# A change to a kernel

A Trainium2 kernel in raw Bass. Each change is traced through the code before it is run; then its result is given, and at the end why.

## The inputs

From the reference program:

~~~python
kernel_name = 'mk_xattn_seq_d1_seqx_r4_2f29ba'
~~~

The reference program's inputs, by name, type and shape:

~~~text
x: float32 [8, 256, 512]
ctx_2048: float32 [8, 256, 512]
L0_xattn_ln1_w: float32 [512]
L0_xattn_ln1_b: float32 [512]
L0_xattn_ln2_w: float32 [512]
L0_xattn_ln2_b: float32 [512]
L0_xattn_maa_x: float32 [512]
L0_xattn_maa_w1: float32 [512, 160]
L0_xattn_maa_w2: float32 [5, 32, 512]
L0_xattn_maa_stack: float32 [5, 512]
L0_xattn_time_decay: float32 [512]
L0_xattn_decay_w1: float32 [512, 64]
L0_xattn_decay_w2: float32 [64, 512]
L0_xattn_faaaa: float32 [32, 16]
L0_xattn_Wr: float32 [512, 512]
L0_xattn_Wk: float32 [512, 512]
L0_xattn_Wv: float32 [512, 512]
L0_xattn_Wg: float32 [512, 512]
L0_xattn_Wo: float32 [512, 512]
L0_xattn_gn_w: float32 [512]
L0_xattn_gn_b: float32 [512]
L0_xattn_ffn_maa_k: float32 [512]
L0_xattn_ffn_maa_r: float32 [512]
L0_xattn_ffn_Wk: float32 [512, 512]
L0_xattn_ffn_Wr: float32 [512, 512]
L0_xattn_ffn_Wv: float32 [512, 512]
~~~

## The kernel

This version passes the check below. Parts that the changes do not touch are left out, as marked.

~~~python
from contextlib import ExitStack
import numpy as np
import concourse.bass as bass
from concourse import mybir
ALU = mybir.AluOpType
ACT = mybir.ActivationFunctionType
AX = mybir.AxisListType
F32 = mybir.dt.float32
B, L, E, H = 8, 256, 512, 32
S = E // H
P = 128
C = E // P
T = L // P
HP = P // S
LORA, NMIX, DEC = 32, 5, 64
EPS = 1e-5
PAIRS = B // 2 - 1
(LN1_W, LN1_B, LN2_W, LN2_B, MAA_X, MAA_STACK, TIME_DECAY, FAAAA, GN_W, GN_B, FFN_MAA_K, FFN_MAA_R,
 PREV_ATT, PREV_FFN, NCOLS) = (0, 1, 2, 3, 4, 5, 10, 11, 12, 13, 14, 15, 16, 16 + B, 16 + 2 * B)
MIXES = (1, 0, 2, 3, 4)
DIRECT = ((0, 0, 4), (1, 0, 4), (2, 0, 4), (4, 0, 2), (4, 2, 2), (8, 0, 1), (8, 1, 1), (8, 2, 1), (8, 3, 1))
ND = len(DIRECT)
LEVELS = (16, 32, 64, 128)
STATE = tuple((m, tuple((c, i) for c in range(C) for i in range(L // (2 * m)))[4 * k:4 * k + 4])
              for m in LEVELS for k in range(C * L // (8 * m)))
# ... lines 26 to 43 stand in the diff
    shape[axis] = n
    return ap.broadcast_to(shape)
def wkv_kernel(nc, x, cols, s0, w1, w2a, w2b, dw1, dw2, wk, wv, wr, wg, wo, fk, fr, fv, ident, headmask, tokmask, out):
    with ExitStack() as ctx:
        def sb(name, shape):
            return ctx.enter_context(nc.sbuf_tensor(name, shape, F32))
        def sem(name):
            return ctx.enter_context(nc.semaphore(name))
        cols_s = sb("cols_s", [P, C, NCOLS])
        s0_s = sb("s0_s", [P, B, C, S])
# ... lines 54 to 57 left out
        w1_s = sb("w1_s", [P, C, NMIX * LORA])
# ... lines 59 to 62 left out
        big = {n: sb(n + "_s", [P, C, E]) for n in ("wk", "wv", "wr", "wg", "wo", "fk", "fr", "fv")}
        pause = sb("pause", [P, 1])
        eps_s = sb("eps_s", [P, T * H])
        half_s = sb("half_s", [P, T * H])
# ... lines 67 to 78 left out
        rT, kT, vT, wT, gT = (sb(n, [P, 2, C * L]) for n in ("rT", "kT", "vT", "wT", "gT"))
# ... lines 80 to 82 left out
        vtok = sb("vtok", [P, T, E])
        kexp = sb("kexp", [P, 4, T, E])
        sring = sb("sring", [P, 4, 512])
        s0bd = sb("s0bd", [P, C, HP, S])
        gsum = sb("gsum", [P, T * H])
        gvar = sb("gvar", [P, T * H])
        gve = sb("gve", [P, T * H])
        grs = sb("grs", [P, T * H])
        cen = vtok
        x1 = tot[:, :].rearrange("p (t e) -> p t e", t=T)
        st2 = sb("st2", [P, T, 6])
        mv2 = sb("mv2", [P, T, 2])
# ... lines 95 to 102 stand in the diff
        kk = xk
        rr = kexp[:, 2, :, :]
        sq = rr
        yb = kexp[:, 3, :, :].rearrange("p t e -> p (t e)").rearrange("p (c l) -> p c l", c=C)
        sx2 = yb
        outt = kexp[:, 3, :, :]
        FA, FB, BA, BB = (ctx.enter_context(nc.psum_tensor(n, [P, 1024], F32)) for n in ("FA", "FB", "BA", "BB"))
        c_loaded = sem("c_loaded")
        w_loaded = {n: sem(n + "_loaded") for n in
                    ("w1", "w2", "dw", "wk", "wv", "wr", "wg", "wo", "fk", "fr", "fv")}
        x_loaded = [sem("x_loaded0"), sem("x_loaded1")]
        half_ready = sem("half_ready")
        u_ready = sem("u_ready")
        names = (
            "st1_ready mv1_ready ve1_ready rs1_ready xhat_ready xhatT_ready xnT_ready sx_ready xin_ready lora_ready "
            "th_ready m2_ready mixm_ready mix_ready dech_ready dec1_ready dec2_ready wexp_ready w_ready "
# ... lines 119 to 125 stand in the diff
        def blocks(ap, m):
            return ap.rearrange("p (n two m) -> p n two m", two=2, m=m)
        def totals(m):
            at = sum(C * L // q for q in (2, 4, 8, 16, 32, 64, 128) if q < m)
            return tot[:, at:at + C * L // m]
        block = ctx.enter_context(nc.Block())
        def walk(eng, steps):
            def run(front, back):
                for name in SCHEDULE:
                    which = front if name[0] == "f" else back
                    if name in steps and which is not None:
                        steps[name](*which)
            run((0, 0, 0), None)
            run((1, 1, 0), (0, 0, 0))
            with eng.Fori(0, PAIRS) as j:
# ... lines 141 to 146 stand in the diff
        def _(sp):
            def load_x(b, par):
                sp.dma_start(xt[:, par], x[b].rearrange("(t p) e -> p t e", p=P)).then_inc(x_loaded[par], 16)
            load_x(0, 0)
            for dst, src in ((cols_s, cols), (ident_s, ident), (hm_s, headmask), (tm_s, tokmask), (s0_s, s0)):
                sp.dma_start(dst[:], src).then_inc(c_loaded, 16)
            sp.dma_start(w1_s[:], w1).then_inc(w_loaded["w1"], 16)
# ... lines 154 to 158 left out
            for n, src in (("wk", wk), ("wv", wv), ("wr", wr), ("wg", wg), ("wo", wo), ("fr", fr), ("fk", fk),
                           ("fv", fv)):
                sp.dma_start(big[n][:], src).then_inc(w_loaded[n], 16)
            def store(b):
                sp.wait_ge(s_["out_ready"], b + 1)
                sp.dma_start(out[b].rearrange("(t p) e -> p t e", p=P), outt).then_inc(s_["stored"], 16)
            def reload(b, par):
                sp.wait_ge(s_["x1_ready"], b - 1)
# ... lines 167 to 174 left out
            reload(B - 1, 1)
            store(B - 3)
            store(B - 2)
            store(B - 1)
            sp.wait_ge(s_["stored"], 16 * B)
        @block.gpsimd
        def _(pool):
            nc.gpsimd.memset(half_s[:], -0.5).then_inc(half_ready, 1)
            nc.gpsimd.memset(eps_s[:], EPS).then_inc(half_ready, 1)
            pool.wait_ge(half_ready, 2)
            pool.wait_ge(c_loaded, 16 * 5)
            for c in range(C):
                nc.gpsimd.tensor_tensor(u_s[:, c, :], hm_s[:], spread(cols_s[:, c, FAAAA:FAAAA + 1], 1, P),
                                        ALU.mult).then_inc(u_ready, 1)
            def inverse_root(mv_ready, mv, ve, ve_ready, rs, rs_ready, b):
                pool.wait_ge(mv_ready, b + 1)
                nc.gpsimd.tensor_tensor(ve[:], mv, eps_s[:, 0:T], ALU.add).then_inc(ve_ready, 1)
                pool.wait_ge(ve_ready, b + 1)
                nc.gpsimd.tensor_tensor(rs[:], ve[:], half_s[:, 0:T], ALU.pow).then_inc(rs_ready, 1)
            def f_stats(b, par, n):
                inverse_root(s_["mv1_ready"], mv1[:, :, 1], ve1, s_["ve1_ready"], rs1, s_["rs1_ready"], b)
            def f_sx(b, par, n):
                pool.wait_ge(s_["xnT_ready"], b + 1)
                if not first(b):
                    pool.wait_ge(s_["mixm_ready"], NMIX * b)
                nc.gpsimd.tensor_tensor(sx[:], xnT[:, :, 0:L], xnT[:, :, 1:L + 1],
                                        ALU.subtract).then_inc(s_["sx_ready"], 1)
            def f_add(j):
                def run(b, par, n):
                    pool.wait_ge(s_["mixm_ready"], NMIX * b + j + 1)
                    slot = xmix[:, j % 3]
                    nc.gpsimd.tensor_tensor(slot, slot, xnT[:, :, 1:L + 1], ALU.add).then_inc(s_["mix_ready"], 1)
                return run
            def b_prod(i):
                m, c0, nc_ = DIRECT[i]
                def run(b, par, n):
# ... lines 211 to 214 left out
                    elif m > 1 and c0 == 0:
                        pool.wait_ge(s_["step_ready"], 7 * b + {2: 1, 4: 2, 8: 3}[m])
                    if i >= 3 or not first(b):
                        pool.wait_ge(s_["score_ready"], ND * b + i - 2)
                    slot = pp[:, i % 3, :]
                    if m == 0:
                        ins = nc.gpsimd.tensor_tensor(slot, r, k, ALU.mult)
                    elif m == 1:
                        ins = nc.gpsimd.tensor_tensor(slot[:, 0:C * L // 2], blocks(r, 1)[:, :, 1, 0],
                                                      blocks(k, 1)[:, :, 0, 0], ALU.mult)
                    else:
                        ins = nc.gpsimd.tensor_tensor(
                            slot.rearrange("p (n i j) -> p n i j", i=m, j=m),
                            spread(blocks(r, m)[:, :, 1, :].unsqueeze(3), 3, m),
                            spread(blocks(k, m)[:, :, 0, :].unsqueeze(2), 2, m), ALU.mult)
                    ins.then_inc(s_["p_ready"], 1)
                return run
            def b_s0bd(b, par, n):
                if not first(b):
                    pool.wait_ge(s_["o_ready"], b)
                nc.gpsimd.tensor_tensor(
                    s0bd[:], spread(s0_s[:, b, :, :].unsqueeze(2), 2, HP),
# ... lines 237 to 247 stand in the diff
            def b_wo(b, par, n):
                inverse_root(s_["mv2_ready"], mv2[:, :, 1], ve2, s_["ve2_ready"], rs2, s_["rs2_ready"], b)
            steps = dict(f_stats=f_stats, f_sx=f_sx, b_s0bd=b_s0bd, b_gn=b_gn, b_wo=b_wo)
            steps.update({f"f_add{j}": f_add(j) for j in range(NMIX)})
            steps.update({f"b_prod{i}": b_prod(i) for i in range(ND)})
            walk(pool, steps)
        @block.tensor
        def _(pe):
            def transpose_tokens(dst, src):
                for t in range(T):
                    for c in range(C):
                        ins = nc.tensor.transpose(dst[:, t * E + c * P:t * E + (c + 1) * P],
                                                  src[:, c * L + t * P:c * L + (t + 1) * P], ident_s[:])
                return ins
            def transpose_channels(dst, src):
                for c in range(C):
                    for t in range(T):
                        ins = nc.tensor.transpose(dst[:, c * L + t * P:c * L + (t + 1) * P],
                                                  src[:, t, c * P:(c + 1) * P], ident_s[:])
                return ins
            def project(dst, weight, src):
                for c in range(C):
                    for q in range(C):
                        ins = nc.tensor.matmul(dst[:, c * L:(c + 1) * L], weight[:, q, c * P:(c + 1) * P],
                                               src[:, q, :], start=(q == 0), stop=(q == C - 1))
                return ins
            def project_tokens(dst, weight, src):
                for t in range(T):
                    for q in range(C):
                        ins = nc.tensor.matmul(dst[:, t * E:(t + 1) * E], src[:, q, t * P:(t + 1) * P],
                                               weight[:, q, :], start=(q == 0), stop=(q == C - 1))
                return ins
            def loaded(name, n=16):
                pe.wait_ge(w_loaded[name], n)
            def f_norm(b, par, n):
                if first(b):
                    pe.wait_ge(c_loaded, 16 * 5)
# ... lines 285 to 290 stand in the diff
                pe.wait_ge(s_["xin_ready"], b + 1)
                if not first(b):
                    pe.wait_ge(s_["g_ready"], b)
                    pe.wait_ge(s_["gate_ready"], b)
                for q in range(C):
                    nc.tensor.matmul(FB[:, 0:L], w1_s[:, q, 0:P], xmix[:, 2, q, :], start=(q == 0), stop=(q == C - 1))
                for q in range(C):
                    ins = nc.tensor.matmul(FB[0:LORA, 512:512 + L], w1_s[:, q, P:P + LORA], xmix[:, 2, q, :],
                                           start=(q == 0), stop=(q == C - 1))
                ins.then_inc(s_["lora_ready"], 1)
            def f_m2(j):
                i = MIXES[j]
                def run(b, par, n):
                    if j == 0:
                        loaded("w2", 32)
                        pe.wait_ge(s_["th_ready"], 2 * b + 2)
                    else:
                        pe.wait_ge(s_["mixm_ready"], NMIX * b + j)
                    for c in range(C):
                        if i < 4:
                            lhs, rhs = w2a_s[32 * i:32 * i + 32, c * P:(c + 1) * P], thA[32 * i:32 * i + 32, :]
                        else:
                            lhs, rhs = w2b_s[:, c * P:(c + 1) * P], thB[:, :]
                        ins = nc.tensor.matmul(FA[:, c * L:(c + 1) * L], lhs, rhs, start=True, stop=True)
                    ins.then_inc(s_["m2_ready"], 1)
                return run
            def f_dec1(b, par, n):
# ... lines 318 to 329 stand in the diff
                ins.then_inc(s_["dec2_ready"], 1)
            def f_proj(read, j, weight, done):
                def run(b, par, n):
                    loaded(weight)
                    pe.wait_ge(s_["mix_ready"], NMIX * b + j + 1)
                    pe.wait_ge(s_[read], b + 1)
                    project(FB, big[weight], xmix[:, j % 3]).then_inc(s_[done], 1)
                return run
            def b_score(i):
                m, c0, nc_ = DIRECT[i]
                dst = BA if i % 2 == 0 else BB
                def run(b, par, n):
# ... lines 342 to 348 stand in the diff
                    else:
                        pe.wait_ge(s_["q_ready"], ND * b + i - 1)
                    slot = pp[:, i % 3, :]
                    if m == 0:
                        for c in range(C):
                            ins = nc.tensor.matmul(dst[:, c * L:(c + 1) * L], u_s[:, c, :], slot[:, c * L:(c + 1) * L],
                                                   start=True, stop=True)
                    else:
                        for h in range(1 if m == 1 else 2):
                            ins = nc.tensor.matmul(dst[:, h * 512:(h + 1) * 512], hm_s[:],
                                                   slot[:, h * 512:(h + 1) * 512], start=True, stop=True)
                    ins.then_inc(s_["score_ready"], 1)
# ... lines 361 to 379 stand in the diff
                    ins.then_inc(s_["ktokT_ready"], 1)
                return run
            def b_kv(q):
                m, pairs = STATE[q]
# ... lines 384 to 389 stand in the diff
                        ins = nc.tensor.matmul(bank[:, j * P:(j + 1) * P],
                                               kexp[:, KEYS_AT[m] + i % per, i // per, c * P:(c + 1) * P],
                                               vtok[:, i // per, c * P:(c + 1) * P], start=True, stop=True)
                    ins.then_inc(s_["kv_ready"], 1)
                return run
            def b_apply(q):
                m, pairs = STATE[q]
                def run(b, par, n):
                    if q == 0:
                        pe.wait_ge(s_["step_ready"], 7 * b + 4)
# ... lines 400 to 402 left out
                    for j, (c, i) in enumerate(pairs):
                        t0 = 2 * m * i + m
                        ins = nc.tensor.matmul(BB[:, c * L + t0:c * L + t0 + m], sring[:, q % 4, j * P:(j + 1) * P],
# ... lines 406 to 410 left out
            def b_s0(b, par, n):
                pe.wait_ge(s_["rstep_ready"], 4 * b + 4)
                pe.wait_ge(s_["s0bd_ready"], b + 1)
                for c in range(C):
                    ins = nc.tensor.matmul(BB[:, c * L:(c + 1) * L],
# ... lines 416 to 419 left out
            def b_att(b, par, n):
                pe.wait_ge(s_["att_ready"], b + 1)
                pe.wait_ge(s_["s_ready"], NS * b + NS)
                transpose_tokens(BA, acc[:, :]).then_inc(s_["attT_ready"], 1)
            def b_gn(b, par, n):
                pe.wait_ge(s_["nrm_ready"], b + 1)
                transpose_channels(BA, cen).then_inc(s_["nrmT_ready"], 1)
            def b_wo(b, par, n):
                loaded("wo")
                pe.wait_ge(s_["y_ready"], b + 1)
                project_tokens(BA, big["wo"], yb).then_inc(s_["wo_ready"], 1)
            def b_norm2(b, par, n):
# ... lines 432 to 448 stand in the diff
                         b_vtok=b_vtok, b_s0=b_s0, b_att=b_att, b_gn=b_gn, b_wo=b_wo, b_norm2=b_norm2,
                         b_ffn=b_ffn, b_out=b_out)
            steps.update({f"f_m2{j}": f_m2(j) for j in range(NMIX)})
            steps.update({f"b_score{i}": b_score(i) for i in range(ND)})
            steps.update({f"b_ktok{m}": b_ktok(l) for l, m in enumerate(LEVELS)})
            steps.update({f"b_kv{q}": b_kv(q) for q in range(NS)})
            steps.update({f"b_apply{q}": b_apply(q) for q in range(NS)})
            walk(pe, steps)
        @block.scalar
        def _(act):
            def col(i):
                return lambda c: cols_s[:, c, i:i + 1]
            def f_norm(b, par, n):
                if first(b):
                    act.wait_ge(c_loaded, 16 * 5)
                else:
                    act.wait_ge(s_["mix_ready"], NMIX * b)
                act.wait_ge(s_["xhatT_ready"], b + 1)
                nc.scalar.activation(xnT[:, :, 0:1], cols_s[:, :, bass.ds(PREV_ATT + b, 1)], ACT.Copy)
                for c in range(C):
                    ins = nc.scalar.activation(xnT[:, c, 1:L + 1], FA[:, c * L:(c + 1) * L], ACT.Identity,
                                               bias=col(LN1_B)(c), scale=col(LN1_W)(c))
                ins.then_inc(s_["xnT_ready"], 1)
            def f_lora(b, par, n):
                act.wait_ge(s_["lora_ready"], b + 1)
                if not first(b):
                    act.wait_ge(s_["m2_ready"], NMIX * b)
                nc.scalar.activation(thA[:], FB[:, 0:L], ACT.Tanh).then_inc(s_["th_ready"], 1)
                ins = nc.scalar.activation(thB[:], FB[0:LORA, 512:512 + L], ACT.Tanh)
                ins.then_inc(s_["th_ready"], 1)
            def f_dec1(b, par, n):
                act.wait_ge(s_["dec1_ready"], b + 1)
                nc.scalar.activation(dech[:], FB[0:DEC, 0:L], ACT.Tanh).then_inc(s_["dech_ready"], 1)
            def f_dec2(b, par, n):
                act.wait_ge(s_["dec2_ready"], b + 1)
                if not first(b):
                    act.wait_ge(s_["o_ready"], b - 1)
                for c in range(C):
                    ins = nc.scalar.activation(wT[:, par, c * L:(c + 1) * L], FB[:, c * L:(c + 1) * L], ACT.Exp,
# ... lines 488 to 490 left out
                nc.scalar.activation(wT[:, par, :], wT[:, par, :], ACT.Exp, scale=-1.0).then_inc(s_["w_ready"], 1)
            def f_proj(done, dst, ready):
                def run(b, par, n):
                    act.wait_ge(s_[done], b + 1)
                    if not first(b):
                        act.wait_ge(s_["o_ready"], b - 1)
                    nc.scalar.copy(dst[:, par, :], FB[:]).then_inc(s_[ready], 1)
                return run
            def f_g(b, par, n):
                act.wait_ge(s_["projg_ready"], b + 1)
                if not first(b):
                    act.wait_ge(s_["y_ready"], b - 1)
# ... lines 503 to 509 stand in the diff
                    act.wait_ge(s_["ktokT_ready"], 4 * b + l + 1)
# ... lines 511 to 523 stand in the diff
                    ins.then_inc(s_["ktok_ready"], 1)
                return run
            def b_att(b, par, n):
                act.wait_ge(s_["cen_ready"], b + 1)
                nc.scalar.activation(sq.rearrange("p t e -> p (t e)"),
                                     cen[:, :, :].rearrange("p t e -> p (t e)"), ACT.Square,
                                     scale=S ** -0.5).then_inc(s_["sq_ready"], 1)
            def b_gn(b, par, n):
                act.wait_ge(s_["nrmT_ready"], b + 1)
                for c in range(C):
                    ins = nc.scalar.activation(yb[:, c, :], BA[:, c * L:(c + 1) * L], ACT.Identity,
                                               bias=col(GN_B)(c), scale=col(GN_W)(c))
                ins.then_inc(s_["y1_ready"], 1)
            def b_norm2(b, par, n):
                act.wait_ge(s_["xhat2T_ready"], b + 1)
                nc.scalar.activation(xn2T[:, :, 0:1], cols_s[:, :, bass.ds(PREV_FFN + b, 1)], ACT.Copy)
                for c in range(C):
                    ins = nc.scalar.activation(xn2T[:, c, 1:L + 1], BA[:, c * L:(c + 1) * L], ACT.Identity,
# ... lines 542 to 555 stand in the diff
                         b_vtok=b_vtok, b_att=b_att, b_gn=b_gn, b_norm2=b_norm2, b_ffn=b_ffn)
            steps.update({f"b_ktok{m}": b_ktok(l) for l, m in enumerate(LEVELS)})
            walk(act, steps)
        @block.vector
        def _(dve):
            def stats(src, st, st_ready, mv, mv_ready, b):
                for t in range(T):
                    ins = nc.vector.bn_stats(st[:, t, :], src[:, t, :])
# ... lines 564 to 569 left out
            def norm(dst, src, mv, rs):
                for t in range(T):
                    ins = nc.vector.tensor_scalar(dst[:, t, :], src[:, t, :], mv[:, t, 0:1], rs[:, t:t + 1],
                                                  ALU.subtract, ALU.mult)
                return ins
            def f_stats(b, par, n):
                dve.wait_ge(x_loaded[par], 16 * n + 16)
                stats(xt[:, par], st1, s_["st1_ready"], mv1, s_["mv1_ready"], b)
            def f_norm(b, par, n):
                dve.wait_ge(s_["rs1_ready"], b + 1)
                if not first(b):
                    dve.wait_ge(s_["xhatT_ready"], b)
                norm(xhat, xt[:, par], mv1, rs1).then_inc(s_["xhat_ready"], 1)
            def f_xin(b, par, n):
                dve.wait_ge(s_["sx_ready"], b + 1)
                if not first(b):
                    dve.wait_ge(s_["projv_ready"], b)
                for c in range(C):
                    ins = nc.vector.scalar_tensor_tensor(out=xmix[:, 2, c, :], in0=sx[:, c, :],
                                                         scalar=cols_s[:, c, MAA_X:MAA_X + 1],
                                                         in1=xnT[:, c, 1:L + 1], op0=ALU.mult, op1=ALU.add)
                ins.then_inc(s_["xin_ready"], 1)
            slot_read = (("projr_ready", 1), ("projg_ready", 1), ("lora_ready", 0), ("dec1_ready", 0), ("projk_ready", 0))
            def f_mix(j):
                def run(b, par, n):
                    dve.wait_ge(s_["m2_ready"], NMIX * b + j + 1)
                    used, behind = slot_read[j]
                    if not (first(b) and behind):
                        dve.wait_ge(s_[used], b + 1 - behind)
                    for c in range(C):
                        at = MAA_STACK + MIXES[j]
                        ins = nc.vector.scalar_tensor_tensor(out=xmix[:, j % 3, c, :],
                                                             in0=FA[:, c * L:(c + 1) * L],
                                                             scalar=cols_s[:, c, at:at + 1], in1=sx[:, c, :],
# ... lines 604 to 610 stand in the diff
            def decay_keys(par, m):
                w = wT[:, par, :] if m == 1 else totals(m)
                k = blocks(kT[:, par, :], m)[:, :, 0, :]
                return nc.vector.tensor_tensor(k, k, spread(blocks(w, 1)[:, :, 1, :], 2, m), ALU.mult)
            def decay_receptances(par, m):
                w = wT[:, par, :] if m == 1 else totals(m)
                r = blocks(rT[:, par, :], m)[:, :, 1, :]
                return nc.vector.tensor_tensor(r, r, spread(blocks(w, 1)[:, :, 0, :], 2, m), ALU.mult)
            def decay_totals(par, m):
                w = wT[:, par, :] if m == 1 else totals(m)
                return nc.vector.tensor_tensor(totals(2 * m), blocks(w, 1)[:, :, 0, 0], blocks(w, 1)[:, :, 1, 0],
                                               ALU.mult)
            def b_step(m):
                last = max(i for i, piece in enumerate(DIRECT) if piece[0] == m)
                def run(b, par, n):
                    dve.wait_ge(s_["p_ready"], ND * b + last + 1)
                    if m == 1:
                        dve.wait_ge(s_["w_ready"], b + 1)
                        if not first(b):
                            dve.wait_ge(s_["out_ready"], b)
                    else:
                        dve.wait_ge(s_["step_ready"], 7 * b + m.bit_length() - 1)
                    decay_totals(par, m)
                    decay_keys(par, m)
                    decay_receptances(par, m).then_inc(s_["step_ready"], 1)
                return run
            def b_sum(i):
                m, c0, nc_ = DIRECT[i]
                src = BA if i % 2 == 0 else BB
                cl = slice(c0 * L, (c0 + nc_) * L)
                def run(b, par, n):
                    if m == 0:
                        dve.wait_ge(s_["v_ready"], b + 1)
                        dve.wait_ge(s_["score_ready"], ND * b + 1)
                        if not first(b):
# ... lines 646 to 651 stand in the diff
                    if m == 1:
                        nc.vector.tensor_tensor(qb[:, 0:512], src[:, 0:512], v.rearrange("p n m -> p (n m)"),
                                                ALU.mult).then_inc(s_["q_ready"], 1)
                        dve.wait_ge(s_["q_ready"], ND * b + i + 1)
                        add = qb[:, 0:512]
                    else:
                        nc.vector.tensor_tensor(qb.rearrange("p (n i j) -> p n i j", i=m, j=m),
                                                src[:].rearrange("p (n i j) -> p n i j", i=m, j=m),
                                                spread(v.unsqueeze(2), 2, m), ALU.mult).then_inc(s_["q_ready"], 1)
                        dve.wait_ge(s_["q_ready"], ND * b + i + 1)
                        add = qs[:, 0:1024 // m]
                        nc.vector.tensor_reduce(add, qb.rearrange("p (n j) -> p n j", j=m), AX.X,
                                                ALU.add).then_inc(s_["qs_ready"], 1)
                        dve.wait_ge(s_["qs_ready"], (ND - 2) * b + i - 1)
                    nc.vector.tensor_tensor(a, a, add.rearrange("p (n m) -> p n m", m=m),
                                            ALU.add).then_inc(s_["acc_ready"], 1)
                    dve.wait_ge(s_["acc_ready"], (ND - 1) * b + i)
                return run
            def b_ktok(l):
                m = LEVELS[l]
                def run(b, par, n):
                    if m == P:
                        return
                    dve.wait_ge(s_["step_ready"], 7 * b + 4 + l)
                    dve.wait_ge(s_["ktokT_ready"], 4 * b + l + 1)
                    decay_totals(par, m)
                    decay_keys(par, m).then_inc(s_["step_ready"], 1)
                return run
# ... lines 680 to 685 stand in the diff
                                            BA[:, q % 2 * 512:q % 2 * 512 + 512].rearrange("p (n k) -> p n k", k=P),
                                            spread(hm_s[:, :].unsqueeze(1), 1, 4),
                                            ALU.mult).then_inc(s_["s_ready"], 1)
                return run
            def b_rstep(l):
                m = LEVELS[l]
                last = max(q for q in range(NS) if STATE[q][0] == m)
                def run(b, par, n):
                    dve.wait_ge(s_["applied"], NS * b + last + 1)
                    dve.wait_ge(s_["step_ready"], 7 * b + 4 + l)
                    if l:
                        dve.wait_ge(s_["rstep_ready"], 4 * b + l)
                    decay_receptances(par, m).then_inc(s_["rstep_ready"], 1)
                return run
            def b_s0(b, par, n):
                dve.wait_ge(s_["o_ready"], b + 1)
# ... lines 702 to 707 stand in the diff
                dve.wait_ge(s_["gsum_ready"], b + 1)
                cf = cen[:, :, :].rearrange("p t e -> p (t e)")
                nc.vector.scalar_tensor_tensor(out=heads(cf), in0=spread(gsum[:, :].unsqueeze(2), 2, S),
                                               scalar=-1.0 / S, in1=heads(BA[:]), op0=ALU.mult,
                                               op1=ALU.add).then_inc(s_["cen_ready"], 1)
# ... lines 713 to 718 stand in the diff
                yf = yb.rearrange("p c l -> p (c l)")
                nc.vector.scalar_tensor_tensor(out=yf, in0=yf, scalar=0.5, in1=gT[:, par, :], op0=ALU.mult,
                                               op1=ALU.mult).then_inc(s_["y_ready"], 1)
            def b_wo(b, par, n):
                dve.wait_ge(s_["wo_ready"], b + 1)
                nc.vector.tensor_tensor(x1.rearrange("p t e -> p (t e)"), BA[:],
                                        xt[:, par].rearrange("p t e -> p (t e)"), ALU.add).then_inc(s_["x1_ready"], 1)
                dve.wait_ge(s_["x1_ready"], b + 1)
                stats(x1, st2, s_["st2_ready"], mv2, s_["mv2_ready"], b)
                dve.wait_ge(s_["rs2_ready"], b + 1)
                norm(xhat2, x1, mv2, rs2).then_inc(s_["xhat2_ready"], 1)
            def b_norm2(b, par, n):
                dve.wait_ge(s_["xn2T_ready"], b + 1)
# ... lines 732 to 738 stand in the diff
                                                             in1=xn2T[:, c, 1:L + 1], op0=ALU.mult, op1=ALU.add)
                    ins.then_inc(s_[ready], 1)
# ... lines 741 to 754 stand in the diff
            steps.update({f"b_step{m}": b_step(m) for m in (1, 2, 4, 8)})
            steps.update({f"b_ktok{m}": b_ktok(l) for l, m in enumerate(LEVELS)})
            steps.update({f"b_kv{q}": b_kv(q) for q in range(NS)})
            steps.update({f"b_rstep{m}": b_rstep(l) for l, m in enumerate(LEVELS)})
            walk(dve, steps)
def kernel(**inputs):
    import concourse.bacc as bacc
# ... lines 762 to 772 left out
    arrays = dict(
        x=a["x"],
        cols=tiles(vectors.T),
        s0=ctx[:, 2:2 + S].reshape(B, C, P, S).transpose(2, 0, 1, 3),
# ... lines 777 to 779 left out
        fk=tiles(a["ffn_Wk"].T), fr=tiles(a["ffn_Wr"].T), fv=tiles(a["ffn_Wv"].T),
# ... lines 781 to 787 left out
    args.append(nc.dram_tensor("out", (B, L, E), F32, kind="ExternalOutput").ap())
# ... lines 789 to 791 left out
~~~

## The check

Each version is built for the chip and then run in the instruction-level simulator with its race detector on. The run must end, and the outputs must be finite and agree with the reference within bounds. A version can fail by a data race, a semaphore race, a deadlock, NaN or inf, wrong values, a read of memory that it has not written, or a refusal by the build. The simulator fills memory that was never written with NaN and refuses most reads of bytes that still belong to an earlier tile.

## Change 1, to the kernel above

~~~diff
--- before.py
+++ after.py
@@ -26,18 +26,19 @@
 NS = len(STATE)
 LEVEL_AT = {m: [p[0] for p in STATE].index(m) for m in LEVELS}
 KEYS_AT = {16: 0, 32: 0, 64: 2, 128: 3}
+ROOT = 12
 SCHEDULE = (
-    "b_prod0", "b_prod1", "b_step1", "f_stats", "b_score0", "b_sum0", "f_norm", "b_prod2", "b_score1", "b_sum1",
-    "b_step2", "b_prod3", "b_prod4", "f_sx", "b_score2", "b_step4", "b_sum2", "f_xin", "b_prod5", "b_score3",
-    "b_sum3", "b_score4", "b_sum4", "b_prod6", "f_lora", "b_score5", "b_sum5", "b_prod7", "f_m20", "b_score6",
-    "f_mix0", "b_sum6", "f_add0", "b_prod8", "b_step8", "f_m21", "b_score7", "b_sum7", "f_dec1", "f_mix1", "f_add1",
-    "b_score8", "b_sum8", "b_s0bd",
-    "b_vtok", "b_ktok16", "f_m22", "f_mix2", "f_add2", "b_kv0", "b_kv1", "b_kv2", "b_apply0", "b_kv3", "b_apply1",
+    "b_prod0", "b_prod1", "b_step1", "f_stats", "b_score0", "b_sum0", "b_prod2", "f_norm", "b_score1", "b_sum1",
+    "b_step2", "b_gate", "b_prod3", "b_prod4", "f_sx", "b_score2", "b_step4", "b_sum2", "f_xin", "b_prod5", "b_score3",
+    "b_sum3", "b_score4", "b_prod6", "f_lora", "b_sum4", "b_score5", "b_sum5", "b_prod7", "b_vtok", "f_m20",
+    "b_score6", "f_mix0", "b_sum6", "f_add0", "b_prod8", "b_step8", "b_score7", "f_dec1", "f_m21", "b_sum7",
+    "f_mix1", "f_add1", "b_ktok16", "b_score8", "b_sum8", "b_s0bd",
+    "f_m22", "f_mix2", "f_add2", "b_kv0", "b_kv1", "b_kv2", "b_apply0", "b_kv3", "b_apply1",
     "b_kv4", "b_apply2", "b_kv5", "b_apply3", "b_kv6", "b_apply4", "b_kv7", "b_apply5", "b_apply6", "b_ktok32",
-    "b_apply7", "b_rstep16", "f_m23", "f_mix3", "f_add3", "b_kv8", "b_kv9", "b_kv10", "b_apply8", "b_kv11", "b_apply9",
-    "b_apply10", "b_ktok64", "b_apply11", "b_rstep32", "f_dec2", "b_kv12", "b_kv13", "b_apply12", "b_ktok128", "b_apply13", "b_rstep64",
-    "b_kv14", "b_apply14", "b_rstep128", "b_s0", "b_att", "f_k", "f_v", "b_gn", "f_m24", "f_mix4", "f_add4", "b_wo", "b_norm2",
-    "f_r", "b_ffn", "b_out", "f_g",
+    "b_apply7", "b_rstep16", "f_dec2", "b_kv8", "b_kv9", "b_kv10", "b_apply8", "b_kv11", "b_apply9",
+    "b_apply10", "b_ktok64", "b_apply11", "b_rstep32", "b_kv12", "b_kv13", "b_apply12", "b_ktok128", "b_apply13",
+    "b_rstep64", "b_kv14", "f_m23", "f_mix3", "f_add3", "b_apply14", "b_rstep128", "b_s0", "b_att", "f_k", "b_gn",
+    "f_v", "b_wo", "f_r", "b_norm2", "f_m24", "f_mix4", "f_add4", "b_ffn", "b_out", "f_g",
 )
 def spread(ap, axis, n):
     shape = list(ap.shape)
@@ -95,8 +96,7 @@
         ve2 = sb("ve2", [P, T])
         rs2 = sb("rs2", [P, T])
         xn2T = sring[:, :, :].rearrange("p q k -> p (q k)")[:, 0:C * (L + 1)].rearrange("p (c l) -> p c l", c=C)
-        qb = kexp[:, 0, :, :].rearrange("p t e -> p (t e)")
-        qs = kexp[:, 1, 0, :]
+        qs = sring[:, 3, :]
         xhat2 = cen
         xk = kexp[:, 0, :, :].rearrange("p t e -> p (t e)").rearrange("p (c l) -> p c l", c=C)
         xr = kexp[:, 1, :, :].rearrange("p t e -> p (t e)").rearrange("p (c l) -> p c l", c=C)
@@ -119,7 +119,7 @@
             "k_ready v_ready r_ready gate_ready g_ready projk_ready projv_ready projr_ready projg_ready "
             "p_ready score_ready q_ready qs_ready acc_ready step_ready vtokT_ready vtok_ready ktokT_ready ktok_ready "
             "kv_ready s_ready rstep_ready applied s0bd_ready o_ready att_ready attT_ready gsum_ready cen_ready sq_ready gvar_ready "
-            "gve_ready grs_ready nrm_ready nrmT_ready y1_ready y_ready wo_ready x1_ready st2_ready mv2_ready ve2_ready "
+            "root_ready nrm_ready nrmT_ready y1_ready y_ready wo_ready x1_ready st2_ready mv2_ready ve2_ready "
             "rs2_ready xhat2_ready xhat2T_ready xn2T_ready sx2_ready xk_ready xr_ready fr_ready rr_ready fk_ready "
             "relu_ready kk_ready fv_ready mul_ready out_ready stored").split()
         s_ = {n: sem(n) for n in names}
@@ -141,6 +141,8 @@
                 run((2 * j + 2, 0, j + 1), (2 * j + 1, 1, j))
                 run((2 * j + 3, 1, j + 1), (2 * j + 2, 0, j + 1))
             run(None, (B - 1, 1, B // 2 - 1))
+        def last(b):
+            return isinstance(b, int) and b == B - 1
         def first(b):
             return isinstance(b, int) and b == 0
         @block.sync
@@ -237,11 +239,7 @@
                     spread(hm_s[:, :].rearrange("p (h s) -> p h s", h=HP).unsqueeze(1), 1, C),
                     ALU.mult).then_inc(s_["s0bd_ready"], 1)
             def b_gn(b, par, n):
-                pool.wait_ge(s_["gvar_ready"], b + 1)
-                nc.gpsimd.tensor_tensor(gve[:], gvar[:], eps_s[:], ALU.add).then_inc(s_["gve_ready"], 1)
-                pool.wait_ge(s_["gve_ready"], b + 1)
-                nc.gpsimd.tensor_tensor(grs[:], gve[:], half_s[:], ALU.pow).then_inc(s_["grs_ready"], 1)
-                pool.wait_ge(s_["grs_ready"], b + 1)
+                pool.wait_ge(s_["root_ready"], ROOT * b + ROOT)
                 c3 = cen[:, :, :].rearrange("p t e -> p (t e)").rearrange("p (h s) -> p h s", s=S)
                 nc.gpsimd.tensor_tensor(c3, c3, spread(grs[:, :].unsqueeze(2), 2, S),
                                         ALU.mult).then_inc(s_["nrm_ready"], 1)
@@ -285,6 +283,7 @@
                 pe.wait_ge(s_["xhat_ready"], b + 1)
                 if not first(b):
                     pe.wait_ge(s_["mixm_ready"], NMIX * b)
+                    pe.wait_ge(s_["out_ready"], b - 1)
                 transpose_channels(FA, xhat).then_inc(s_["xhatT_ready"], 1)
             def f_lora(b, par, n):
                 loaded("w1")
@@ -318,12 +317,16 @@
                 loaded("dw", 32)
                 pe.wait_ge(s_["mix_ready"], NMIX * b + 1)
                 pe.wait_ge(s_["th_ready"], 2 * b + 2)
+                if not first(b):
+                    pe.wait_ge(s_["vtok_ready"], b)
                 for q in range(C):
                     ins = nc.tensor.matmul(FB[0:DEC, 0:L], dw1_s[:, q, :], xmix[:, 0, q, :],
                                            start=(q == 0), stop=(q == C - 1))
                 ins.then_inc(s_["dec1_ready"], 1)
             def f_dec2(b, par, n):
                 pe.wait_ge(s_["dech_ready"], b + 1)
+                if not first(b):
+                    pe.wait_ge(s_["ktok_ready"], 4 * b - 3)
                 for c in range(C):
                     ins = nc.tensor.matmul(FB[:, c * L:(c + 1) * L], dw2_s[:, c * P:(c + 1) * P], dech[:],
                                            start=True, stop=True)
@@ -342,7 +345,7 @@
                     pe.wait_ge(s_["p_ready"], ND * b + i + 1)
                     if i == 0:
                         pe.wait_ge(u_ready, C)
-                        pe.wait_ge(s_["out_ready"], b)
+                        pe.wait_ge(s_["rr_ready"], b)
                     elif i == 1:
                         if not first(b):
                             pe.wait_ge(s_["relu_ready"], b)
@@ -361,19 +364,22 @@
                 return run
             def b_vtok(b, par, n):
                 pe.wait_ge(s_["v_ready"], b + 1)
-                pe.wait_ge(s_["q_ready"], ND * b + ND)
-                transpose_tokens(BA, vT[:, par, :]).then_inc(s_["vtokT_ready"], 1)
+                if not last(b):
+                    pe.wait_ge(s_["th_ready"], 2 * b + 4)
+                transpose_tokens(FB, vT[:, par, :]).then_inc(s_["vtokT_ready"], 1)
             def b_ktok(l):
                 m = LEVELS[l]
                 def run(b, par, n):
                     pe.wait_ge(s_["step_ready"], 7 * b + (4, 5, 6, 7)[l])
                     if l == 0:
                         pe.wait_ge(s_["vtok_ready"], b + 1)
+                        if not last(b):
+                            pe.wait_ge(s_["dech_ready"], b + 2)
                     else:
                         pe.wait_ge(s_["s_ready"], NS * b + LEVEL_AT[m])
                     src = kT[:, par, :]
                     if m < P:
-                        ins = transpose_tokens(BA, src)
+                        ins = transpose_tokens(BA if l else FB, src)
                     else:
                         for c in range(C):
                             ins = nc.tensor.transpose(BA[:, c * P:(c + 1) * P], src[:, c * L:c * L + P], ident_s[:])
@@ -384,6 +390,8 @@
                 bank, per = BA[:, q % 2 * 512:], max(P // (2 * m), 1)
                 def run(b, par, n):
                     pe.wait_ge(s_["ktok_ready"], 4 * b + LEVELS.index(m) + 1)
+                    if q < 2:
+                        pe.wait_ge(s_["q_ready"], ND * b + ND)
                     if q >= LEVEL_AT[m] + 2:
                         pe.wait_ge(s_["s_ready"], NS * b + q - 1)
                     for j, (c, i) in enumerate(pairs):
@@ -432,17 +440,18 @@
                 pe.wait_ge(s_["xhat2_ready"], b + 1)
                 transpose_channels(BA, xhat2).then_inc(s_["xhat2T_ready"], 1)
             def b_ffn(b, par, n):
+                loaded("fk")
+                pe.wait_ge(s_["xk_ready"], b + 1)
+                project(BB, big["fk"], xk).then_inc(s_["fk_ready"], 1)
                 loaded("fr")
                 pe.wait_ge(s_["xr_ready"], b + 1)
                 project_tokens(BA, big["fr"], xr).then_inc(s_["fr_ready"], 1)
-                loaded("fk")
-                pe.wait_ge(s_["xk_ready"], b + 1)
-                project(BB, big["fk"], xk).then_inc(s_["fk_ready"], 1)
             def b_out(b, par, n):
                 loaded("fv")
-                pe.wait_ge(s_["rr_ready"], b + 1)
                 pe.wait_ge(s_["kk_ready"], b + 1)
-                project_tokens(BA, big["fv"], kk).then_inc(s_["fv_ready"], 1)
+                if not last(b):
+                    pe.wait_ge(s_["mixm_ready"], NMIX * (b + 2))
+                project_tokens(FA, big["fv"], kk).then_inc(s_["fv_ready"], 1)
             steps = dict(f_norm=f_norm, f_lora=f_lora, f_dec1=f_dec1, f_dec2=f_dec2,
                          f_k=f_proj("wexp_ready", 1, "wk", "projk_ready"), f_v=f_proj("k_ready", 2, "wv", "projv_ready"),
                          f_r=f_proj("v_ready", 3, "wr", "projr_ready"), f_g=f_proj("r_ready", 4, "wg", "projg_ready"),
@@ -503,7 +512,7 @@
                 nc.scalar.activation(gT[:, par, :], FB[:], ACT.Tanh, scale=0.5).then_inc(s_["gate_ready"], 1)
             def b_vtok(b, par, n):
                 act.wait_ge(s_["vtokT_ready"], b + 1)
-                nc.scalar.copy(vtok[:, :, :].rearrange("p t e -> p (t e)"), BA[:]).then_inc(s_["vtok_ready"], 1)
+                nc.scalar.copy(vtok[:, :, :].rearrange("p t e -> p (t e)"), FB[:]).then_inc(s_["vtok_ready"], 1)
             def b_ktok(l):
                 m = LEVELS[l]
                 def run(b, par, n):
@@ -511,13 +520,13 @@
                     if l == 0:
                         if not first(b):
                             act.wait_ge(s_["stored"], 16 * b)
-                        act.wait_ge(s_["acc_ready"], (ND - 1) * (b + 1))
                     else:
                         act.wait_ge(s_["kv_ready"], NS * b + LEVEL_AT[LEVELS[1]])
                     if m < P:
                         at = {16: 0, 32: 4, 64: 6}[m]
                         for i in range(P // (2 * m)):
-                            ins = nc.scalar.activation(kexp[:, KEYS_AT[m] + i, :, :].rearrange("p t e -> p (t e)"), BA[:],
+                            ins = nc.scalar.activation(kexp[:, KEYS_AT[m] + i, :, :].rearrange("p t e -> p (t e)"),
+                                                       (BA if l else FB)[:],
                                                        ACT.Copy, scale=tm_s[:, at + i:at + i + 1])
                     else:
                         ins = nc.scalar.copy(kexp[:, KEYS_AT[m], 0, :], BA[:, 0:E])
@@ -542,14 +551,14 @@
                                                bias=col(LN2_B)(c), scale=col(LN2_W)(c))
                 ins.then_inc(s_["xn2T_ready"], 1)
             def b_ffn(b, par, n):
-                act.wait_ge(s_["fr_ready"], b + 1)
-                nc.scalar.activation(rr.rearrange("p t e -> p (t e)"), BA[:], ACT.Tanh,
-                                     scale=0.5).then_inc(s_["rr_ready"], 1)
                 act.wait_ge(s_["fk_ready"], b + 1)
                 kf = kk.rearrange("p c l -> p (c l)")
                 nc.scalar.activation(kf, BB[:], ACT.Relu).then_inc(s_["relu_ready"], 1)
                 act.wait_ge(s_["relu_ready"], b + 1)
                 nc.scalar.activation(kf, kf, ACT.Square).then_inc(s_["kk_ready"], 1)
+                act.wait_ge(s_["fr_ready"], b + 1)
+                nc.scalar.activation(rr.rearrange("p t e -> p (t e)"), BA[:], ACT.Tanh,
+                                     scale=0.5).then_inc(s_["rr_ready"], 1)
             steps = dict(f_norm=f_norm, f_lora=f_lora, f_dec1=f_dec1, f_dec2=f_dec2,
                          f_k=f_proj("projk_ready", kT, "k_ready"), f_v=f_proj("projv_ready", vT, "v_ready"),
                          f_r=f_proj("projr_ready", rT, "r_ready"), f_g=f_g,
@@ -604,7 +613,7 @@
                                                              op0=ALU.add, op1=ALU.mult)
                     ins.then_inc(s_["mixm_ready"], 1)
                 return run
-            def f_g(b, par, n):
+            def b_gate(b, par, n):
                 dve.wait_ge(s_["gate_ready"], b + 1)
                 nc.vector.scalar_tensor_tensor(out=gT[:, par, :], in0=gT[:, par, :], scalar=1.0, in1=FB[:],
                                                op0=ALU.add, op1=ALU.mult).then_inc(s_["g_ready"], 1)
@@ -646,6 +655,9 @@
                             dve.wait_ge(s_["attT_ready"], b)
                         nc.vector.tensor_tensor(acc[:], src[:], vT[:, par, :], ALU.mult).then_inc(s_["q_ready"], 1)
                         return
+                    qb = wT[:, par, :]
+                    if m == 1:
+                        dve.wait_ge(s_["step_ready"], 7 * b + 1)
                     v = blocks(vT[:, par, cl], m)[:, :, 0, :]
                     a = blocks(acc[:, cl], m)[:, :, 1, :]
                     dve.wait_ge(s_["score_ready"], ND * b + i + 1)
@@ -680,6 +692,8 @@
             def b_kv(q):
                 def run(b, par, n):
                     dve.wait_ge(s_["kv_ready"], NS * b + q + 1)
+                    if q == 3:
+                        dve.wait_ge(s_["acc_ready"], (ND - 1) * (b + 1))
                     if q >= 4:
                         dve.wait_ge(s_["applied"], NS * b + q - 3)
                     nc.vector.tensor_tensor(sring[:, q % 4, :].rearrange("p (n k) -> p n k", k=P),
@@ -702,6 +716,25 @@
                 nc.vector.tensor_tensor(acc[:], BB[:], acc[:], ALU.add).then_inc(s_["att_ready"], 1)
             def heads(ap):
                 return ap.rearrange("p (h s) -> p h s", s=S)
+            def root(b):
+                i32 = mybir.dt.int32
+                steps = [
+                    lambda: nc.vector.tensor_scalar(gve[:], gvar[:], EPS, None, ALU.add),
+                    lambda: nc.vector.tensor_scalar(gsum[:].bitcast(i32), gve[:].bitcast(i32), 1, None,
+                                                    ALU.logical_shift_right),
+                    lambda: nc.vector.tensor_scalar(grs[:].bitcast(i32), gsum[:].bitcast(i32), -1.0,
+                                                    float(0x5F3759DF), ALU.mult, ALU.add)]
+                steps += [
+                    lambda: nc.vector.tensor_tensor(gsum[:], grs[:], grs[:], ALU.mult),
+                    lambda: nc.vector.scalar_tensor_tensor(out=gsum[:], in0=gsum[:], scalar=-0.5, in1=gve[:],
+                                                           op0=ALU.mult, op1=ALU.mult),
+                    lambda: nc.vector.scalar_tensor_tensor(out=grs[:], in0=gsum[:], scalar=1.5, in1=grs[:],
+                                                           op0=ALU.add, op1=ALU.mult)] * 3
+                assert len(steps) == ROOT
+                for i, step in enumerate(steps):
+                    step().then_inc(s_["root_ready"], 1)
+                    if i < ROOT - 1:
+                        dve.wait_ge(s_["root_ready"], ROOT * b + i + 1)
             def b_att(b, par, n):
                 dve.wait_ge(s_["attT_ready"], b + 1)
                 nc.vector.tensor_reduce(gsum[:], heads(BA[:]), AX.X, ALU.add).then_inc(s_["gsum_ready"], 1)
@@ -713,6 +746,8 @@
                 dve.wait_ge(s_["sq_ready"], b + 1)
                 nc.vector.tensor_reduce(gvar[:], heads(sq.rearrange("p t e -> p (t e)")), AX.X,
                                         ALU.add).then_inc(s_["gvar_ready"], 1)
+                dve.wait_ge(s_["gvar_ready"], b + 1)
+                root(b)
             def b_gn(b, par, n):
                 dve.wait_ge(s_["y1_ready"], b + 1)
                 dve.wait_ge(s_["g_ready"], b + 1)
@@ -732,7 +767,7 @@
                 nc.vector.tensor_tensor(sx2, xn2T[:, :, 0:L], xn2T[:, :, 1:L + 1],
                                         ALU.subtract).then_inc(s_["sx2_ready"], 1)
                 dve.wait_ge(s_["sx2_ready"], b + 1)
-                for dst, at, ready in ((xr, FFN_MAA_R, "xr_ready"), (xk, FFN_MAA_K, "xk_ready")):
+                for dst, at, ready in ((xk, FFN_MAA_K, "xk_ready"), (xr, FFN_MAA_R, "xr_ready")):
                     for c in range(C):
                         ins = nc.vector.scalar_tensor_tensor(out=dst[:, c, :], in0=sx2[:, c, :],
                                                              scalar=cols_s[:, c, at:at + 1],
@@ -741,14 +776,14 @@
             def b_out(b, par, n):
                 dve.wait_ge(s_["fv_ready"], b + 1)
                 rf = rr.rearrange("p t e -> p (t e)")
-                nc.vector.scalar_tensor_tensor(out=rf, in0=rf, scalar=1.0, in1=BA[:], op0=ALU.add,
+                nc.vector.scalar_tensor_tensor(out=rf, in0=rf, scalar=1.0, in1=FA[:], op0=ALU.add,
                                                op1=ALU.mult).then_inc(s_["mul_ready"], 1)
                 dve.wait_ge(s_["mul_ready"], b + 1)
                 nc.vector.scalar_tensor_tensor(out=outt.rearrange("p t e -> p (t e)"), in0=rf, scalar=0.5,
                                                in1=x1.rearrange("p t e -> p (t e)"), op0=ALU.mult,
                                                op1=ALU.add).then_inc(s_["out_ready"], 1)
             dve.wait_ge(c_loaded, 16 * 5)
-            steps = dict(f_stats=f_stats, f_norm=f_norm, f_xin=f_xin, f_g=f_g, b_s0=b_s0, b_att=b_att, b_gn=b_gn,
+            steps = dict(f_stats=f_stats, f_norm=f_norm, f_xin=f_xin, b_gate=b_gate, b_s0=b_s0, b_att=b_att, b_gn=b_gn,
                          b_wo=b_wo, b_norm2=b_norm2, b_out=b_out)
             steps.update({f"f_mix{j}": f_mix(j) for j in range(NMIX)})
             steps.update({f"b_sum{i}": b_sum(i) for i in range(ND)})
~~~

### Trace

1. The hunks in order.
 - SCHEDULE: new order of steps, a `b_gate` step, and `ROOT = 12`.
 - `qb` leaves kexp slot 0 and `qs` moves to `sring[:, 3, :]`.
 - Semaphores: `gve_ready` and `grs_ready` go, `root_ready` comes.
 - `last(b)` is added.
 - Pool `b_gn`: the pow chain goes and a `root_ready` wait comes.
 - PE `f_norm` (FA) gains an `out_ready` wait.
 - PE `f_dec1` and `f_dec2` (FB) gain `vtok_ready` and `ktok_ready` waits.
 - PE `b_score0` waits for `rr_ready` in place of `out_ready`.
 - PE `b_vtok` and the first `b_ktok` move from BA to FB.
 - PE `b_kv` gains a `q_ready` wait.
 - PE `b_ffn` swaps fr and fk. `b_out` moves from BA to FA, loses `rr_ready` and gains `mixm_ready`.
 - ACT `b_vtok` and the first `b_ktok` read FB, and the `acc_ready` wait goes.
 - ACT `b_ffn`: relu and square come before the tanh into rr.
 - DVE: `f_g` becomes `b_gate`, `qb` becomes `wT[:, par, :]`, `b_kv` gains an `acc_ready` wait, `root` is added, xk and xr swap, and `b_out` reads FA.

2. FB in a middle walk, back b=1 and front f=2. Does the token transpose of v overwrite something live?
 - `b_gate` reads FB for item 1 and makes `g_ready` 2. PE `f_lora` waits for `g_ready` and `gate_ready` 2.
 - ACT then makes `th_ready` 6, and `b_vtok` waits for `2 * b + 4` = 6.
 - `f_dec1` waits for `vtok_ready` 2. `b_ktok16` waits for `dech_ready` 3. `f_dec2` waits for `ktok_ready` 4·2−3 = 5 = 4·1+1.
 - Then `f_k` waits for `wexp_ready`.
 Every handover has a wait, and the schedule order agrees on PE, ACT and DVE. No cycle appears.

3. FB in the last walk, b=7 with no front: `b_vtok` skips the `th_ready` wait, and `f_g` of item 7 left FB to be read by `b_gate`. Is that read over?
 - PE `b_score5` precedes `b_vtok` and waits for `q_ready` 63+4 = 67, which is `b_sum3`.
 - DVE issues `b_gate` before `b_sum2` and `b_sum3`. The Trainium skill's VectorE page says the next op starts after the pipe drains, and its TensorE page calls the VectorE queue strict FIFO.
 - `b_gate` itself waits for `gate_ready`, so the ACT tanh read is covered too.
 The `b_score5` wait closes this.

4. First walk, f=0, back None: all new waits sit under `not first(b)`. At f=1, `out_ready` needs 0, `vtok_ready` 1 and `ktok_ready` 1, all met in that walk by item 0.

5. `qb` in `wT[:, par, :]`: who still needs the decays?
 - Only `b_step1` reads wT (`w = wT[:, par, :] if m == 1`), and `b_sum1` waits for `step_ready` 7b+1.
 - The next writer of that parity is ACT `f_dec2` at b+2, which waits for `o_ready` b+1, after all sums of b.
 - The row has 1024 words, and m=8 needs 16·8·8 = 1024.
 This holds.

6. `qs` in sring slot 3: m=2 uses 512 words, an exact fit.
 - xn2T covers words 0 to 1027, below 1536.
 - The previous item's slot 3 readers on PE are applies 3, 7 and 11, and `b_rstep` waits on `applied` in DVE order.
 - This item's kv3 writes slot 3 after `acc_ready` 8(b+1).
 This holds.

7. kexp no longer carries qb and qs, so ACT `b_ktok16` needs only the previous item's uses finished. `stored` 16·b implies `out_ready` b, hence fv's read of kk and the use of rr. The removed `acc_ready` wait is not missed here.

8. BA: `b_kv` with q<2 waits for `q_ready` 9b+9, so the sum8 read is over. `b_score0` writes BA of item b after `rr_ready` b, the tanh read of BA for item b−1. `b_score1` keeps its `relu_ready` wait for BB. Both hold.

9. `root`: 3 + 3·3 = 12 steps, matching ROOT.
 - The waits run 12b+1 to 12b+11, and Pool waits for 12b+12.
 - The shift is on an int32 view by 1. The multiply and add run in fp32, so the seed loses low bits. Three Newton steps, grs·(1.5 − 0.5·gve·grs²), absorb that.
 - gsum is reused after cen was made, since `sq_ready` follows `cen_ready`.
 - Each operand is a 4-byte SBUF tile of one shape.
 No fault shows.

10. FA: `b_out` writes FA after `mixm_ready` 5(b+2), which is mix4 of f=b+1. PE issues `f_m24` earlier, so there is no deadlock. DVE reads FA and raises `out_ready` b+1, and the next front `f_norm` at f=b+2 waits for exactly b+1. In the last walk the older read by `b_out(6)` precedes `b_sum0` on DVE, which the score waits cover. The bank is sound.

11. rr: who orders its tanh before its use in `b_out`?
 - ACT `b_ffn` at b=0: wait `fk_ready` 1, Relu, wait `relu_ready` 1, Square raising `kk_ready` 1, then `act.wait_ge(s_["fr_ready"], b + 1)` and the Tanh that writes `rr`, raising `rr_ready` 1.
 - PE `b_out`: `loaded("fv")`, `pe.wait_ge(s_["kk_ready"], b + 1)`, the `mixm_ready` wait, then the FA matmuls raising `fv_ready` 1. The line `pe.wait_ge(s_["rr_ready"], b + 1)` is gone.
 - DVE `b_out`: `dve.wait_ge(s_["fv_ready"], b + 1)`, then at once `scalar_tensor_tensor(out=rf, in0=rf, ...)` with rf a view of rr.
 `kk_ready` fires before the Tanh is issued. So the chain kk → fv → DVE says nothing about rr.

12. Could another path supply the order?
 - `mixm_ready` comes from DVE `f_mix4`, scheduled before `b_ffn`. Its waits (`m2_ready`, `projk_ready`) precede the Tanh.
 - PE's earlier fr matmuls show only that BA was written, not that ACT read it and wrote rr.
 - DVE's step before `b_out` is `b_norm2`, which feeds the matmuls and cannot follow the Tanh.
 - The one printed wait left on `rr_ready` is PE's in `b_score0`, in the next walk.
 - The DVE lines of `b_out` are printed without a gap, and none waits on rr.
 So the ACT write and the DVE read and rewrite of kexp slot 2 have no order between them.

13. What does it look like in time? At b=0, PE finishes fr, then starts eight fv matmuls 512 columns wide, while ACT does the Tanh after `fr_ready`. The Tanh will probably finish first, so the values would likely be right. The engines are independent, as the Trainium skill's overview says, with only semaphores between them. The check runs a race detector, and the missing order exists on every schedule and for every item.

14. Weighing: the handovers of FA, FB, BA, wT and sring all close on printed waits, and `root` is consistent. The one fault is rr. Dropping `rr_ready` from PE `b_out` also removed the order that DVE had through `fv_ready`, and the swap in ACT `b_ffn` puts `kk_ready` ahead of the Tanh. The forecast is a data race on rr, between ACT's Tanh and DVE's `b_out`, first met at item 0.

Verdict before the run: it fails with a data race (chance of passing: 4 in 100).

### Result

The version failed with a data race.

~~~text
RaceCondition: Single-core race (core 0)
READ(kexp) without proper synchronization with prior op WRITE(kexp) which is Activation instruction #55, but this READ is only synchronized with Activation instructions through #54.
Prior Instruction I-2614 : ACT Activation wait:S[fr_ready]>=1 out=[dt.float32@kexp_set+2048:[[4096, 128], [1, 1024]]] in=[dt.float32@BA_set:[[1024, 128], [1, 1024]], 0, 0.5, 0] func=ActivationFunctionType.Tanh  update:S[rr_ready]++1
Current Instruction I-3173 : DVE TensorScalarPtr wait:S[fv_ready]>=1 out=[dt.float32@kexp_set+2048:[[4096, 128], [1, 1024]]] in=[dt.float32@kexp_set+2048:[[4096, 128], [1, 1024]], 1, dt.float32@FA_set:[[1024, 128], [1, 1024]]] op0=AluOpType.add reverse0=False op1=AluOpType.mult reverse1=False apply_transpose=False is_tensor_scalar_addr=False is_scalar_tensor_tensor=True is_tensor_tensor_scan=False negate_second_output=False  update:S[mul_ready]++1
~~~

## Trying a fix

Step 11 found this fault. Prior ACT I-2614 is its Tanh into `rr`, `kexp` offset 2048 or slot 2; current DVE I-3173 is `b_out`'s first instruction, whose wait `fv_ready`>=1 covers ACT only through #54, not #55. DVE reads `rr`, so it must wait for `rr_ready` b+1.

~~~diff
--- before.py
+++ after.py
@@ -776,4 +776,5 @@
             def b_out(b, par, n):
                 dve.wait_ge(s_["fv_ready"], b + 1)
+                dve.wait_ge(s_["rr_ready"], b + 1)
                 rf = rr.rearrange("p t e -> p (t e)")
                 nc.vector.scalar_tensor_tensor(out=rf, in0=rf, scalar=1.0, in1=FA[:], op0=ALU.add,
~~~

The Tanh raises `rr_ready` once per item, so b+1 orders its write before DVE's read and rewrite of `rr`. PE issues the fr matmuls before `b_out`, and the Tanh needs only them, so no cycle arises. PE stays free to start fv before the Tanh. The remaining risk is a second fault behind the first, in the new FB handovers, the aliases of `wT` and `sring`, or the int32 seed of `root`; the printed waits appear to cover them. Chance of passing: 87 in 100.

The patched version passed the check.

The pass confirms that `b_out`'s wait on `rr_ready` cures the fault; the patched version was not run on a chip. DVE must have `rr` there anyway, so nothing of the change is given up. The wait in PE `b_out` would do too, but fv could then no longer start before the Tanh. The forecast's "the Tanh needs only them" is false: ACT issues it after the Square, behind `fk_ready` and `relu_ready`. The change's other hunks were tested only together.

## Why change 1 failed

The deciding rule is from the Trainium skill's overview: engines run in parallel and only semaphores order them. Before the change two things protected DVE's read of `rr`: PE `b_out` waited for `rr_ready`, and ACT issued the Tanh ahead of the Square.

On a chip. A late Tanh would leave DVE reading old bytes, or would overwrite its product. How often the Tanh is late is not run; the eight matmuls probably hide it.

The trace in hindsight. Steps 11 and 12 decided it.

Step 12 is false in "DVE's step before `b_out` is `b_norm2`": where a front runs, `f_mix4` lies between them; only the last walk fits. The conclusion stands, since `f_mix4` does not wait on the Tanh either. Step 3's "the next op starts after the pipe drains" drops the page's qualifier that an op not held starts earlier.

Step 5's "after all sums of b" leans on `o_ready`, whose increment is in left-out lines.

The counts 67, 1028, 12 and eight matmuls hold. The patched version keeps every other hunk of the change, so its pass agrees with the handovers that the trace found closed, for the simulator only.

To carry over. When a wait is removed from one engine or an engine's outputs are reordered, list every consumer that was ordered only through that wait, and check that the remaining semaphore is raised after the write it needs.
